# A change to a kernel

A Trainium2 kernel in raw Bass. Each change is traced through the code before it is run; then its result is given, and at the end why.

## The inputs

The reference program's inputs, by name, type and shape:

~~~text
L0_attn_x: float32 [8, 1024, 256]
L0_attn_Wq: float32 [1024, 256]
L0_attn_Wk: float32 [1024, 256]
L0_attn_Wv: float32 [2048, 256]
L0_attn_Wb: float32 [16, 256]
L0_attn_Wa: float32 [16, 256]
L0_attn_A_log: float32 [16]
L0_attn_dt_bias: float32 [16]
L0_attn_Wo: float32 [256, 2048]
L0_attn_conv_q: float32 [1024, 4]
L0_attn_conv_k: float32 [1024, 4]
L0_attn_conv_v: float32 [2048, 4]
L0_ffn_w_gate: int32 [768, 256]
L0_ffn_w_up: int32 [768, 256]
L0_ffn_w_down: int32 [256, 768]
L1_attn_Wqkv: float32 [768, 256]
L1_attn_Wout: float32 [256, 256]
L1_ffn_W_r: float32 [256, 256]
L1_ffn_W_k: float32 [256, 256]
L1_ffn_W_v: float32 [256, 256]
L1_ffn_mu_r: float32 [256]
L1_ffn_mu_k: float32 [256]
~~~

## The kernel

This version passes the check below. Parts that the changes do not touch are left out, as marked.

~~~python
from contextlib import ExitStack
import concourse.bass as bass
from concourse import mybir
F32 = mybir.dt.float32
I32 = mybir.dt.int32
ALU = mybir.AluOpType
ACT = mybir.ActivationFunctionType
AX = mybir.AxisListType.X
P = 128
B, T, D = 8, 1024, 256
G = 512
GROUPS = T // G
NT = G // P
KT = D // P
HID = 768
HT = HID // P
H, DK, DV = 16, 64, 128
PAIRS = H // 2
C = 64
CHUNKS = G // C
SUB = 32
HALF = CHUNKS // 2
CELLS = HALF * PAIRS
TAPS = 4
QK_TILES = 2 * PAIRS
CONV_TILES = QK_TILES + H
AH, HD = 16, 16
BLK = 64
HB = P // HD
LN_EPS = 1e-5
L2_EPS = 1e-6
# ... lines 32 to 39 stand in the diff
    for m in range(HT):
        order += [f"g1{m}"] + {0: ["d0"], 4: ["x0s"]}.get(m, [])
    order += ["k0s", "r0s", "d1", "v0s", "x1s", "k1s", "r1s", "x0a", "q00", "q01", "v1s", "va0", "vd00", "vd01", "x1a"]
    for h in range(2):
        if h == 1:
            order += ["q10", "q11", "va1", "x0u", "vd10", "vd11"]
# ... lines 46 to 52 left out
CONST_COLS = [("ident", P), ("later", P), ("upto", P), ("ones", P), ("upto_s", C), ("ident_s", C)]
CONST_COLS += [("sel", 2 * P), ("ind", 2), ("vmask", 2 * HD), ("amask", BLK), ("hmask", HB)]
CONST_COLS += [("rope", T // P * 2 * HD)]
CONST_AT = {}
# ... lines 57 to 61 left out
def bass_macaron(nc, x_in, w_gate, w_up, w_down, wq, wk, wv, wab, a_log, dt_bias, wo, conv_w,
                 w_qk, w_va, w_out, w_r, w_k, w_v, mu, consts, out):
    ctx = ExitStack()
    with ctx:
        def sb(name, cols, dt=F32):
            return ctx.enter_context(nc.sbuf_tensor(name, [P, cols], dt))
        def sem(name):
            return ctx.enter_context(nc.semaphore(name))
        def v3(ap, a):
            return ap.rearrange("p (a b) -> p a b", a=a)
        def over(ap, n, w):
            return ap.unsqueeze(1).broadcast_to([ap.shape[0], n, w])
        def each(ap, n, w):
            return ap.unsqueeze(2).broadcast_to([ap.shape[0], n, w])
# ... lines 76 to 79 left out
        WQ, WK = WQK2[:, 0:KT * H * DK], WQK2[:, KT * H * DK:2 * KT * H * DK]
        WV = sb("WV", KT * H * DV)
        WAB = sb("WAB", KT * 2 * H)
        WO = sb("WO", H * D)
        CW = sb("CW", CONV_TILES * TAPS)
# ... lines 85 to 94 left out
        def cst(name):
            at, w = CONST_AT[name]
            return CST[:, at:at + w]
        HIST = sb("HIST", CONV_TILES * (TAPS - 1))
# ... lines 99 to 102 left out
        XT = sb("XT", KT * (G + 1))
# ... lines 104 to 108 left out
        KQ = sb("KQ", PAIRS * 2 * G)
        VO = sb("VO", H * G)
        SC = sb("SC", 12300)
        FEAT = 4
        ST = sb("ST", CHUNKS * FEAT * PAIRS)
        NBR = sb("NBR", CHUNKS * PAIRS)
        NBG = sb("NBG", CHUNKS * PAIRS)
        DCR = sb("DCR", CHUNKS * PAIRS)
        CE = sb("CE", 3 * CHUNKS * PAIRS)
# ... lines 118 to 120 left out
        def bank(i):
            return PS[:, i, :]
        def sc(at, n):
            return SC[:, at:at + n]
        AT = sc(0, CHUNKS * PAIRS * C)
        SQ = sc(0, 4 * G)
        VCH = sc(4096, 2048)
        PRE = [sc(6144 + (G + 3) * i, G + 3) for i in range(4)]
        Y = [sc(8204 + G * i, G) for i in range(5)]
        TH = sc(10764, 2 * G)
        CP = sc(2048, 9 * 64)
        FT = sc(11788, NT * FEAT * H)
        GU = sc(11788, G)
        KH = GU
        PT_ALL = WQK2[:, :]
# ... lines 136 to 139 left out
        GAM, DM, DB, DG = (WO[:, 2048 + G * i:2048 + G * i + G] for i in range(4))
# ... lines 141 to 179 left out
        pre_ready = sem("pre_ready")
        halo_ready = sem("halo_ready")
# ... lines 182 to 188 left out
        proj_free = sem("proj_free")
        ssq_ps = sem("ssq_ps")
        kk_ready = sem("kk_ready")
        ft_ready = sem("ft_ready")
        st_ps = sem("st_ps")
        st_ready = sem("st_ready")
        cum_ps = sem("cum_ps")
        cum_ready = sem("cum_ready")
        gdn_ready = sem("gdn_ready")
        gu_ready = sem("gu_ready")
        dg_ready = sem("dg_ready")
        mr_ready = sem("mr_ready")
        decay_ps = sem("decay_ps")
        beta_ps = sem("beta_ps")
        dm_ready = sem("dm_ready")
# ... lines 204 to 212 stand in the diff
        qg_ready = sem("qg_ready")
        gathered = sem("gathered")
        m_loaded = sem("m_loaded")
        sub_done = sem("sub_done")
        spilled = sem("spilled")
# ... lines 218 to 284 left out
        halves = [(0, C), (C, P)]
# ... lines 286 to 290 left out
        def diagonal(half, e, b):
            lo = C * e + SUB * b
# ... lines 293 to 301 left out
        def _(sp):
            for dst, src, _w in ints:
                sp.dma_start(dst, src).then_inc(loaded, 16)
            for dst, src in plain:
                sp.dma_start(dst[:, :], src).then_inc(loaded, 16)
            sp.dma_start(NEGA[:, :], a_log.rearrange("(o h) -> o h", o=1).broadcast_to([P, H])).then_inc(loaded, 16)
            sp.dma_start(DTB[:, :], dt_bias.rearrange("(o h) -> o h", o=1).broadcast_to([P, H])).then_inc(loaded, 16)
            def load(row, p):
                sp.dma_start(v3(XS[p], NT), x_in[bass.ds(row, G), :].rearrange("(t p) d -> p t d", p=P)).then_inc(x_loaded, 16)
            def store(row, p):
                for k in range(2):
                    sp.wait_ge(x_final, 1)
                    sp.sem_inc(x_final, -1)
                    sp.dma_start(out[bass.ds(row + k * 2 * P, 2 * P), :].rearrange("(t p) d -> p t d", p=P),
                                 v3(XS[p][:, 2 * D * k:2 * D * k + 2 * D], 2)).then_inc(stored, 16)
                sp.wait_ge(stored, 32)
                sp.sem_inc(stored, -32)
            def load_qkv():
                for dst, src in ((WQ, wq), (WK, wk), (WV[:, :], wv)):
                    sp.dma_start(dst, src).then_inc(qkv_back, 16)
            def gather(half):
                sp.wait_ge(at_ready, HALF)
                sp.sem_inc(at_ready, -HALF)
# ... lines 325 to 336 left out
            def scatter(half):
# ... lines 338 to 340 left out
                for e in range(2):
                    sp.dma_start(v3(ND[C * e:C * e + SUB, :], CELLS), cell_rows(cells_nat)[e, 0]).then_inc(d_back, 16)
            def inverse_traffic():
                gather(0)
                sp.dma_start(M, cells_in[0]).then_inc(m_loaded, 16)
                gather(1)
                spill()
                sp.dma_start(M, cells_in[1]).then_inc(m_loaded, 16)
# ... lines 349 to 380 left out
        def _(dve):
# ... lines 382 to 392 left out
            def normal(k, x, xn, ready):
                dve.wait_ge(rstd_ready, 1)
                dve.sem_inc(rstd_ready, -1)
                for t in range(2 * k, 2 * k + 2):
                    v.tensor_scalar(xn[:, D * t:D * t + D], x[:, D * t:D * t + D], MVR[:, 2 * t:2 * t + 1],
                                    RSTD[:, t:t + 1], ALU.subtract, ALU.mult).then_inc(ready, 1)
# ... lines 399 to 430 left out
            def tail(p):
# ... lines 432 to 451 left out
                def mix(h, n):
# ... lines 453 to 455 left out
                    xt = v3(XT[:, :], KT)
# ... lines 457 to 464 left out
                    for w, dst, ready in ((0, XR, xr_ready), (1, XK, xk_ready)):
# ... lines 466 to 468 left out
                        i.then_inc(ready, 1)
# ... lines 470 to 481 left out
                def rotate(h, t):
# ... lines 483 to 485 left out
                    at = CONST_AT["rope"][0] + (p * NT + 2 * h + t) * 2 * HD
# ... lines 487 to 497 left out
                def spread(h, t):
# ... lines 499 to 501 left out
                    v.tensor_tensor(out=v3(VBD[:, t * G:t * G + G], 16), in0=v3(ps, 16),
                                    in1=over(cst("vmask"), 16, 2 * HD), op=ALU.mult).then_inc(free, 1)
                def soft(h, i):
# ... lines 505 to 508 left out
                    v.tensor_tensor(out=s, in0=v3(ps, HB), in1=over(cst("amask"), HB, BLK), op=ALU.add).then_inc(free, 1)
# ... lines 510 to 512 left out
                    v.tensor_tensor(out=s, in0=s, in1=each(AMX[:, :], HB, BLK), op=ALU.subtract).then_inc(sc_ready, 1)
                    dve.drain()
                def sums(i):
                    dve.wait_ge(e_ready, 1)
                    dve.sem_inc(e_ready, -1)
                    v.tensor_reduce(AMX[:, :], v3(SCB[i % 2], HB), AX, ALU.add)
                    dve.drain()
                    v.reciprocal(RSUM[:, (i % 2) * HB:(i % 2) * HB + HB], AMX[:, :])
                    dve.drain()
                def scaled(h, i):
# ... lines 523 to 525 left out
                    at = i // 2 * D + i % 2 * P
                    v.tensor_tensor(out=v3(OB[:, at:at + P], HB), in0=v3(ps[:, 0:P], HB),
                                    in1=each(RSUM[:, (i % 2) * HB:(i % 2) * HB + HB], HB, HD), op=ALU.mult).then_inc(free, 1)
# ... lines 529 to 628 left out
            def decay_and_beta():
# ... lines 630 to 658 left out
                v.tensor_tensor(out=ft[:, :, 0, :], in0=p, in1=over(NEGA[:, :], NT, H), op=ALU.mult)
                dve.drain()
            def conv_finish(i):
                dve.wait_ge(cth_ready, 1)
                dve.sem_inc(cth_ready, -1)
                th, y = TH[:, (i % 2) * G:(i % 2) * G + G], Y[i % 5]
                if i < QK_TILES:
                    dst, ready = KQ[:, (i ^ 1) * G:(i ^ 1) * G + G], qk_ready
                    v.scalar_tensor_tensor(dst, th, 1.0, y, ALU.add, ALU.mult).then_inc(ready, 1)
                else:
                    n = i - QK_TILES
                    vch = VCH[:, (n // 2 % 2) * 1024:(n // 2 % 2) * 1024 + 1024]
# ... lines 671 to 678 stand in the diff
                    for j in range(TAPS - 1):
                        op = v.scalar_tensor_tensor(y, pre[:, j:j + G], CW[:, i * TAPS + j:i * TAPS + j + 1], y,
                                                    ALU.mult, ALU.add)
                        if j == 0:
                            op.then_inc(proj_free, 1)
                        if j < TAPS - 2:
# ... lines 685 to 694 stand in the diff
                ssq = v3(bank(4)[:, 0:NT * 2 * H], NT)
                v.tensor_scalar(ft[:, :, 3, :], ssq[:, :, 0:H], 4 * L2_EPS ** 2, RMS_EPS, ALU.max, ALU.mult)
# ... lines 697 to 702 stand in the diff
                dst = ST[:, :].rearrange("p (t r f n) -> p t r f n", t=NT, r=2, f=FEAT)
                for h, (lo, hi) in enumerate(halves):
                    for r in range(2):
                        v.tensor_copy(dst[lo:hi, :, r, :, :], src[lo:hi, r, :, :, :, h])
                dve.drain()
                st = ST[:, :].rearrange("p (c f n) -> p c f n", c=CHUNKS, f=FEAT)
# ... lines 709 to 745 stand in the diff
                vo = VO[:, :].rearrange("p (n t) -> p n t", n=H)
                for m in range(4 * x, 4 * x + 4):
                    i = v.scalar_tensor_tensor(v3(R[:, m * DV:m * DV + DV], 2),
                                               v3(bank(x)[:, (m % 4) * DV:(m % 4) * DV + DV], 2),
                                               NBG[:, c * PAIRS + m:c * PAIRS + m + 1],
                                               vo[:, 2 * m:2 * m + 2, c * C:c * C + C], ALU.mult, ALU.add)
                i.then_inc(r_ready, 1)
            def normalise(c, x):
# ... lines 754 to 756 left out
                v.tensor_tensor(out=v3(ON[:, 512 * x:512 * x + 512], 4), in0=v3(bank(3 + x), 4),
                                in1=each(FR[:, 4 * x:4 * x + 4], 4, DV), op=ALU.mult).then_inc(on_ready, 1)
# ... lines 759 to 767 left out
            def keys(c):
                dve.wait_ge(ktr_ps, 1)
                dve.sem_inc(ktr_ps, -1)
                v.tensor_tensor(out=v3(KH, PAIRS), in0=v3(bank(2), PAIRS),
                                in1=each(DCR[:, c * PAIRS:c * PAIRS + PAIRS], PAIRS, C), op=ALU.mult).then_inc(kh_ready, 1)
            def mean_square(c):
# ... lines 774 to 778 left out
                at = c * FEAT * PAIRS + 3 * PAIRS
                v.scalar_tensor_tensor(MS[:, :], MS[:, :], 1.0 / DV, ST[:, at:at + PAIRS], ALU.mult, ALU.add).then_inc(ms_ready, 1)
                dve.drain()
            def projected(t, x):
                dve.wait_ge(wo_ps, 1)
                dve.sem_inc(wo_ps, -1)
                xt = x[:, t * D:t * D + D]
                v.tensor_tensor(out=xt, in0=xt, in1=bank(2)[:, 0:D], op=ALU.add).then_inc(wo_free, 1)
            def recurrence(p):
                rest = tail(1 - p)
                def fill(n):
                    for _ in range(n):
                        next(rest)
# ... lines 792 to 831 left out
            with dve.Fori(0, B) as b:
                v.memset(S[:, 0:PAIRS * DV], 0.0)
                v.memset(HIST[:, :], 0.0)
                dve.drain()
                for p in range(2):
                    dve.wait_ge(x_loaded, 16)
                    dve.sem_inc(x_loaded, -16)
# ... lines 839 to 848 stand in the diff
        @block.gpsimd
        def _(pool):
            q = nc.gpsimd
            def rstd(k):
                pool.wait_ge(var_ready, 1)
# ... lines 854 to 856 left out
            def tail():
                def rotated():
                    for t in range(2):
                        pool.wait_ge(rope_ready, 1)
                        pool.sem_inc(rope_ready, -1)
                        cols = slice(t * G, t * G + G)
                        q.tensor_tensor(out=QKR[:, cols], in0=QKR[:, cols], in1=RB[:, cols], op=ALU.add).then_inc(qkr_ready, 1)
                def masked_keys(i):
# ... lines 865 to 867 left out
                    for r in range(2):
                        n = (i % 2) * 2 + r
                        at = i % 2 * HG + (2 * (i // 2) + r) * BLK
                        q.tensor_tensor(out=v3(KM[:, n * G:n * G + G], HB), in0=over(KTT[:, at:at + BLK], HB, BLK),
                                        in1=each(cst("hmask"), HB, BLK), op=ALU.mult).then_inc(km_ready, 1)
# ... lines 873 to 918 left out
                    yield
                    rstd(h)
                    yield
                yield
                yield
# ... lines 924 to 955 stand in the diff
                    w = SUB - 1 - j
                    tmp = v3(TMP[:, 0:j * w], j)
                    q.tensor_tensor(out=tmp, in0=each(cells[:, 0:j, j], j, w), in1=over(cells[:, j, j + 1:SUB], j, w),
                                    op=ALU.mult)
                    pool.drain()
                    q.tensor_tensor(out=cells[:, 0:j, j + 1:SUB], in0=cells[:, 0:j, j + 1:SUB], in1=tmp, op=ALU.add)
                    pool.drain()
            def finish_cells():
                q.memset(M[:, 0:SUB * SUB:SUB + 1], 1.0)
# ... lines 965 to 976 stand in the diff
                    fill(FILL[c][0])
                    if c < 3:
                        substitute(1 + 10 * c, 6 + 10 * c)
                    if c < CHUNKS:
                        fill(FILL[c][1])
                    if c < 3:
                        substitute(6 + 10 * c, 11 + 10 * c)
                    if c == 2:
                        finish_cells()
# ... lines 986 to 991 left out
                    fill(FILL[c][2])
# ... lines 993 to 997 left out
            with pool.Fori(0, B * GROUPS) as n:
                for k in (0, 1, 0, 1):
                    rstd(k)
                for i in range(QK_TILES):
                    pre, hist = PRE[i % 4], HIST[:, i * 3:i * 3 + 3]
                    pool.wait_ge(pre_ready, 1)
                    pool.sem_inc(pre_ready, -1)
# ... lines 1005 to 1017 stand in the diff
        @block.scalar
        def _(act):
            a = nc.scalar
            def xt_copy():
                act.wait_ge(xt_ps_act, 1)
                act.sem_inc(xt_ps_act, -1)
                a.activation(XT[:, 1:G + 1], bank(0), ACT.Copy).then_inc(xt_act, 1)
            def ffn():
                xt_copy()
                for m in range(HT):
# ... lines 1028 to 1030 left out
                    a.activation(FTH[:, s * G:s * G + G], bank(2 + s), ACT.Tanh, scale=0.5 * W_SCALE).then_inc(th_ready, 1)
            def tail():
                def transposed(name):
# ... lines 1034 to 1037 left out
                    a.activation(v3(XT[:, :], KT)[:, :, 1 + HG * h:1 + HG * h + HG], v3(ps, KT), ACT.Copy).then_inc(free, 1)
                    act.drain().then_inc(txs_ready if name[2] in "su" else txt_ready, 1)
                def gate(h, m):
# ... lines 1041 to 1044 left out
                    a.activation(TTH[:, s * HG:s * HG + HG], ps[:, 0:HG], ACT.Tanh, scale=0.5 * W_SCALE).then_inc(tth_ready, 1)
                def squared(h, n):
# ... lines 1047 to 1055 left out
                    a.activation(RT, ps, ACT.Tanh, scale=0.5).then_inc(free, 1)
                    act.drain().then_inc(ka_ready, 1)
                def values_t(h):
# ... lines 1059 to 1061 left out
                    a.activation(VTOK, ps, ACT.Copy).then_inc(free, 1)
                    act.drain().then_inc(vtok_ready, 1)
                def exponent(i):
# ... lines 1065 to 1067 left out
                    a.activation(s, s, ACT.Exp, scale=HD ** -0.5).then_inc(e_ready, 1)
                    act.drain().then_inc(p_ready, 1)
                def weights_t(h, i):
# ... lines 1071 to 1073 left out
                    a.activation(PT[i % 2], ps, ACT.Copy).then_inc(free, 1)
# ... lines 1075 to 1103 left out
                for h in range(2):
# ... lines 1105 to 1111 left out
                    for k, dst in enumerate((QT, KTT)):
# ... lines 1113 to 1115 left out
                        a.activation(dst, ps, ACT.Copy).then_inc(free, 1)
# ... lines 1117 to 1135 left out
                    a.activation(OT, ps, ACT.Copy).then_inc(free, 1)
# ... lines 1137 to 1147 left out
            def tanh_of(i):
                act.wait_ge(conv_ready, 1)
                act.sem_inc(conv_ready, -1)
                a.activation(TH[:, (i % 2) * G:(i % 2) * G + G], Y[i % 5], ACT.Tanh,
                             scale=0.5).then_inc(cth_ready, 1)
            def square(i):
                act.wait_ge(qk_ready, 1)
                act.sem_inc(qk_ready, -1)
                a.activation(SQ[:, (i % 4) * G:(i % 4) * G + G], KQ[:, (i ^ 1) * G:(i ^ 1) * G + G],
                             ACT.Square).then_inc(sq_ready, 1)
            def v_copy(n):
                dst = VO[:, :].rearrange("p (n v c t) -> p n v c t", n=PAIRS, v=2, c=CHUNKS)
# ... lines 1160 to 1188 stand in the diff
                for lo, _hi in halves:
                    i = a.activation(QP[lo + SUB:lo + C, y * G:y * G + G], ps[lo + SUB:lo + C, :], ACT.Copy)
                i.then_inc(qp_ready, 1)
            def inverse_t(k, y, ps):
                at = v3(AT[:, k * CELLS * C:(k + 1) * CELLS * C], CELLS)
                act.wait_ge(ti_ps, 1)
                act.sem_inc(ti_ps, -1)
                for lo, _hi in halves:
                    i = a.activation(at[lo:lo + SUB, 16 * y:16 * y + 16, SUB:C], v3(ps[lo:lo + SUB, :], 16), ACT.Copy)
                i.then_inc(ti_ready, 1)
            def recurrence():
                rest = tail()
                def fill(n):
                    for _ in range(n):
                        next(rest)
                def output(c, x):
                    act.wait_ge(ot_ps, 1)
                    act.sem_inc(ot_ps, -1)
                    a.activation(VO[:, :].rearrange("p (n t) -> p n t", n=H)[:, 8 * x:8 * x + 8, c * C:c * C + C],
                                 v3(bank(2), 8), ACT.Copy).then_inc(ot_free, 1)
# ... lines 1209 to 1217 left out
                for c in range(CHUNKS):
# ... lines 1219 to 1226 left out
                    for x in range(2):
                        act.wait_ge(u_ps, 1)
                        act.sem_inc(u_ps, -1)
                        a.activation(US[c % 2][:, 512 * x:512 * x + 512], bank(x), ACT.Copy).then_inc(u_ready, 1)
# ... lines 1231 to 1239 left out
                    fill(FILL[c][2])
# ... lines 1241 to 1245 left out
                square_out(CHUNKS - 1, 1)
                fill(FILL[CHUNKS][0])
                fill(FILL[CHUNKS][1])
                output(CHUNKS - 1, 0)
                fill(FILL[CHUNKS][2])
# ... lines 1251 to 1276 stand in the diff
                ffn()
                xt_copy()
                act.wait_ge(z_ready, 1)
                act.sem_inc(z_ready, -1)
# ... lines 1281 to 1296 stand in the diff
        @block.tensor
        def _(pe):
            def mm(out_, l, r, start=True, stop=True):
                return nc.tensor.matmul(out_, l, r, start=start, stop=stop)
            def tr(out_, in_):
                return nc.tensor.matmul(out_, in_, ident, is_transpose=True, start=True, stop=True)
            def xt(k, lo=0, n=G):
                return XT[:, k * (G + 1) + 1 + lo:k * (G + 1) + 1 + lo + n]
            def transposes():
                for t in range(NT):
# ... lines 1307 to 1339 left out
            def tail():
# ... lines 1341 to 1389 left out
                def scores(h, i):
                    ps = claim(f"sc{h}{i}")
                    for r in range(2):
                        pe.wait_ge(km_ready, 1)
                        pe.sem_inc(km_ready, -1)
                        n, at = (i % 2) * 2 + r, i % 2 * HG + (2 * (i // 2) + r) * BLK
# ... lines 1396 to 1404 left out
                def weighted(h, i):
# ... lines 1406 to 1408 left out
                    for n in range(4):
                        for r in range(2):
                            at = (2 * (i // 2) + r) * D + (i % 2 * 4 + n) * 2 * HD
# ... lines 1412 to 1544 left out
            def after_conv(i):
                if i < QK_TILES:
                    pe.wait_ge(sq_ready, 1)
                    pe.sem_inc(sq_ready, -1)
                    for t in range(NT):
                        col = t * 2 * H + (i % 2) * H + i // 2 * 2
                        j = mm(bank(4)[:, col:col + 2], SQ[:, (i % 4) * G + t * P:(i % 4) * G + t * P + P], cst("ind"))
                    if i == QK_TILES - 1:
                        j.then_inc(ssq_ps, 1)
                    return
                pe.wait_ge(vch_ready, 1)
                pe.sem_inc(vch_ready, -1)
                n = (i - QK_TILES) // 2
                if (i - QK_TILES) % 2 == 0:
                    return
                if n >= 1:
                    pe.wait_ge(b56_free, 2)
# ... lines 1562 to 1568 stand in the diff
                for t in range(NT):
                    for k in range(KT):
# ... lines 1571 to 1599 stand in the diff
                for n, w in enumerate(("upto", "later", "ones")):
# ... lines 1601 to 1628 stand in the diff
                    for lo, _hi in halves:
                        i = mm(ps[lo + SUB:lo + C, (m % 16) * SUB:(m % 16) * SUB + SUB],
                               AT[lo:lo + SUB, at + SUB:at + C], ND[lo:lo + SUB, m * SUB:m * SUB + SUB])
                i.then_inc(qp_ps, 1)
            def inverse_t(half, y, ps):
                for m in range(16 * y, 16 * y + 16):
                    at = (half * CELLS + m) * C
                    for lo, _hi in halves:
                        i = mm(ps[lo:lo + SUB, (m % 16) * SUB:(m % 16) * SUB + SUB],
                               QP[lo + SUB:lo + C, m * SUB:m * SUB + SUB], AT[lo + SUB:lo + C, at + SUB:at + C])
                        if half == 0 and m == 0 and lo == 0:
                            i.then_inc(nd_free, 1)
                i.then_inc(ti_ps, 1)
            def recurrence():
                rest = tail()
                def fill(n):
                    for _ in range(n):
                        next(rest)
# ... lines 1647 to 1715 left out
                pe.wait_ge(qg_ready, 1)
                pe.sem_inc(qg_ready, -1)
# ... lines 1718 to 1791 left out
                projected(NT - 1)
# ... lines 1793 to 1799 left out
            pe.sem_inc(w_ready, -1)
            with pe.Fori(0, B * GROUPS) as n:
                ffn()
                transposes()
                xt_both()
# ... lines 1805 to 1814 stand in the diff
            for _ in tail():
                pass
def make_constants(np):
    f = np.float32
    p = np.arange(P)
    same = (p[:, None] // C) == (p[None, :] // C)
    r, col = p % C, np.arange(C)
    parts = {
        "ident": np.eye(P),
        "later": same & (r[:, None] > r[None, :]),
        "upto": same & (r[:, None] <= r[None, :]),
        "ones": same,
        "upto_s": r[:, None] <= col[None, :],
# ... lines 1828 to 1877 left out
~~~

## The check

Each version is built for the chip and then run in the instruction-level simulator with its race detector on. The run must end, and the outputs must be finite and agree with the reference within bounds. A version can fail by a data race, a semaphore race, a deadlock, NaN or inf, wrong values, a read of memory that it has not written, or a refusal by the build. The simulator fills memory that was never written with NaN and refuses most reads of bytes that still belong to an earlier tile.

## Change 1, to the kernel above

~~~diff
--- before.py
+++ after.py
@@ -32,8 +32,9 @@
 RMS_EPS = 1e-6
 W_SCALE = 1.0 / 127.0
 HG = G // 2
-FILL_FIRST = 6
-FILL = [(2, 2, 2)] * (CHUNKS - 2) + [(1, 1, 1)] * 3
+FILL_FIRST = 11
+FILL = [(2, 2, 2)] * 5 + [(1, 1, 1)] * 3 + [(1, 0, 0)]
+PREP = QK_TILES + 5
 def tail_ring():
     order = ["x0f", "x1f"]
     order += [f"g0{m}" for m in range(HT)]
@@ -204,9 +205,9 @@
         gam_ready = sem("gam_ready")
         gam_bank = sem("gam_bank")
         gam_free = sem("gam_free")
-        gam_used = sem("gam_used")
         kq_ps = sem("kq_ps")
         gram_free = sem("gram_free")
+        exp_read = sem("exp_read")
         at_ready = sem("at_ready")
         prep_used = sem("prep_used")
         dm_free = sem("dm_free")
@@ -671,8 +672,11 @@
                     dst = vch.rearrange("p (c h t) -> p c h t", c=CHUNKS, h=2)[:, :, n % 2, :]
                     v.scalar_tensor_tensor(dst, v3(th, CHUNKS), 1.0, v3(y, CHUNKS), ALU.add,
                                            ALU.mult).then_inc(vch_ready, 1)
-            def projections(tiles):
-                for i in tiles:
+            def projections():
+                for i in range(CONV_TILES):
+                    c = i - PREP
+                    if 0 <= c - 1 < CHUNKS:
+                        grams(c - 1)
                     y, pre = Y[i % 5], PRE[i % 4]
                     dve.wait_ge(halo_ready, 1)
                     dve.sem_inc(halo_ready, -1)
@@ -685,10 +689,18 @@
                             dve.drain()
                         else:
                             op.then_inc(conv_ready, 1)
-                    if i > tiles[0]:
+                    if i > 0:
                         conv_finish(i - 1)
-                conv_finish(tiles[-1])
-            def scalars():
+                    if i == QK_TILES + 2:
+                        norms()
+                    if i == QK_TILES + 3:
+                        by_chunk()
+                    if i == QK_TILES + 4:
+                        decayed()
+                    if 0 <= c < CHUNKS:
+                        masks(c)
+                conv_finish(CONV_TILES - 1)
+            def norms():
                 ft = FT[:, :].rearrange("p (t f h) -> p t f h", t=NT, f=FEAT)
                 dve.wait_ge(ssq_ps, 1)
                 dve.sem_inc(ssq_ps, -1)
@@ -697,6 +709,7 @@
                 v.tensor_scalar(cp(0), ssq[:, :, H:2 * H], 4 * L2_EPS ** 2, None, ALU.max)
                 dve.drain()
                 v.reciprocal(cp(8), cp(0)).then_inc(kk_ready, 1)
+            def by_chunk():
                 dve.wait_ge(st_ps, 1)
                 dve.sem_inc(st_ps, -1)
                 src = bank(7).rearrange("p (r t f n h) -> p r t f n h", r=2, t=NT, f=FEAT, h=2)
@@ -709,37 +722,41 @@
                 v.scalar_tensor_tensor(v3(NBR[:, :], CHUNKS), st[:, :, 1, :], -1.0, st[:, :, 2, :],
                                        ALU.mult, ALU.mult).then_inc(st_ready, 1)
                 dve.drain().then_inc(gdn_ready, 1)
+            def decayed():
+                st = ST[:, :].rearrange("p (c f n) -> p c f n", c=CHUNKS, f=FEAT)
                 dve.wait_ge(cum_ready, 1)
                 dve.sem_inc(cum_ready, -1)
                 v.tensor_tensor(out=NBG[:, :], in0=CE[:, 0:64], in1=NBR[:, :], op=ALU.mult)
                 v.tensor_tensor(out=v3(DCR[:, :], CHUNKS), in0=v3(CE[:, 64:128], CHUNKS), in1=st[:, :, 2, :],
                                 op=ALU.mult).then_inc(gdn_ready, 1)
-            def prepare():
-                for c in range(CHUNKS):
-                    dve.wait_ge(dm_ready, 1)
-                    dve.sem_inc(dm_ready, -1)
-                    dve.wait_ge(mr_ready, 1)
-                    dve.sem_inc(mr_ready, -1)
-                    v.tensor_tensor(out=DM, in0=DM, in1=DB, op=ALU.mult)
-                    dve.wait_ge(beta_ps, 1)
-                    dve.sem_inc(beta_ps, -1)
-                    dve.drain()
-                    v.tensor_tensor(out=DB, in0=DM, in1=bank(3), op=ALU.mult)
-                    dve.drain()
-                    for x in range(2):
-                        dve.wait_ge(kq_ps, 1)
-                        dve.sem_inc(kq_ps, -1)
-                        ps = bank(4 + 2 * (c % 2) + x).rearrange("p (n k t) -> p n k t", n=4, k=2)
-                        at = c * G + x * 4 * C
-                        ns = slice(4 * x, 4 * x + 4)
-                        v.tensor_tensor(out=v3(PT_ALL[:, at:at + 4 * C], 4), in0=ps[:, :, 1, :], in1=v3(DM, PAIRS)[:, ns],
+            def masks(c):
+                dve.wait_ge(dm_ready, 1)
+                dve.sem_inc(dm_ready, -1)
+                dve.wait_ge(mr_ready, 1)
+                dve.sem_inc(mr_ready, -1)
+                v.tensor_tensor(out=DM, in0=DM, in1=DB, op=ALU.mult)
+                dve.wait_ge(beta_ps, 1)
+                dve.sem_inc(beta_ps, -1)
+                dve.drain()
+                v.tensor_tensor(out=DB, in0=DM, in1=bank(7), op=ALU.mult)
+                dve.drain()
+            def grams(c):
+                for x in range(2):
+                    dve.wait_ge(kq_ps, 1)
+                    dve.sem_inc(kq_ps, -1)
+                    ps = bank(5 + x).rearrange("p (n k t) -> p n k t", n=4, k=2)
+                    at = c * G + x * 4 * C
+                    ns = slice(4 * x, 4 * x + 4)
+                    v.tensor_tensor(out=v3(PT_ALL[:, at:at + 4 * C], 4), in0=ps[:, :, 1, :], in1=v3(DM, PAIRS)[:, ns],
+                                    op=ALU.mult)
+                    i = v.tensor_tensor(out=v3(AT[:, at:at + 4 * C], 4), in0=ps[:, :, 0, :], in1=v3(DB, PAIRS)[:, ns],
                                         op=ALU.mult)
-                        i = v.tensor_tensor(out=v3(AT[:, at:at + 4 * C], 4), in0=ps[:, :, 0, :], in1=v3(DB, PAIRS)[:, ns],
-                                            op=ALU.mult)
-                    i.then_inc(at_ready, 1)
-                    dve.drain().then_inc(gram_free, 1)
-                    dve.drain().then_inc(prep_used, 1)
-                    dve.drain().then_inc(dm_free, 1)
+                    if x == 0:
+                        i.then_inc(gram_free, 1)
+                i.then_inc(at_ready, 1)
+                dve.drain().then_inc(gram_free, 1)
+                dve.drain().then_inc(prep_used, 1)
+                dve.drain().then_inc(dm_free, 1)
             def right_side(c, x):
                 dve.wait_ge(ks_ps, 1)
                 dve.sem_inc(ks_ps, -1)
@@ -839,10 +856,7 @@
                     first_ffn(XS[p])
                     xt_copy()
                     decay_and_beta()
-                    projections(range(QK_TILES))
-                    scalars()
-                    prepare()
-                    projections(range(QK_TILES, CONV_TILES))
+                    projections()
                     recurrence(p)
             for _ in tail(1):
                 pass
@@ -924,32 +938,6 @@
                 yield
                 yield
                 yield
-            def prepare():
-                def scaled_query(c):
-                    qc = KQ[:, :].rearrange("p (n k t) -> p n k t", n=PAIRS, k=2)[:, :, 1, c * C:c * C + C]
-                    q.tensor_tensor(out=qc, in0=qc, in1=v3(GAM, PAIRS), op=ALU.mult).then_inc(gam_free, 1)
-                for c in range(CHUNKS):
-                    st = c * (FEAT * PAIRS)
-                    if c >= 1:
-                        pool.wait_ge(gam_ready, 1)
-                        pool.sem_inc(gam_ready, -1)
-                    q.tensor_tensor(out=v3(GU, PAIRS), in0=each(ST[:, st:st + PAIRS], PAIRS, C),
-                                    in1=over(cst("upto_s"), PAIRS, C), op=ALU.mult).then_inc(gu_ready, 1)
-                    if c >= 1:
-                        pool.wait_ge(prep_used, 1)
-                        pool.sem_inc(prep_used, -1)
-                    q.tensor_tensor(out=v3(DG, PAIRS), in0=each(NBR[:, c * PAIRS:c * PAIRS + PAIRS], PAIRS, C),
-                                    in1=over(cst("ident_s"), PAIRS, C), op=ALU.mult).then_inc(dg_ready, 1)
-                    q.tensor_tensor(out=v3(DB, PAIRS), in0=each(ST[:, st + 2 * PAIRS:st + 3 * PAIRS], PAIRS, C),
-                                    in1=over(cst("upto_s"), PAIRS, C), op=ALU.mult).then_inc(mr_ready, 1)
-                    if c >= 1:
-                        scaled_query(c - 1)
-                pool.wait_ge(gam_ready, 1)
-                pool.sem_inc(gam_ready, -1)
-                pool.wait_ge(prep_used, 1)
-                pool.sem_inc(prep_used, -1)
-                scaled_query(CHUNKS - 1)
-                pool.drain().then_inc(qg_ready, 1)
             cells = M.rearrange("p (j i) -> p j i", j=SUB)
             def substitute(first, last):
                 for j in range(first, last):
@@ -965,12 +953,54 @@
                 pool.drain()
                 q.tensor_copy(v3(TMP, SUB), M.rearrange("p (j i) -> p i j", j=SUB))
                 pool.drain().then_inc(sub_done, 1)
+            def prepare():
+                def scaled_query(c):
+                    qc = KQ[:, :].rearrange("p (n k t) -> p n k t", n=PAIRS, k=2)[:, :, 1, c * C:c * C + C]
+                    q.tensor_tensor(out=qc, in0=qc, in1=v3(GAM, PAIRS), op=ALU.mult).then_inc(gam_free, 1)
+                def sums(c):
+                    st = c * (FEAT * PAIRS)
+                    q.tensor_tensor(out=v3(GU, PAIRS), in0=each(ST[:, st:st + PAIRS], PAIRS, C),
+                                    in1=over(cst("upto_s"), PAIRS, C), op=ALU.mult).then_inc(gu_ready, 1)
+                    if c == 0:
+                        pool.wait_ge(gdn_ready, 1)
+                        pool.sem_inc(gdn_ready, -1)
+                    q.tensor_tensor(out=v3(DG, PAIRS), in0=each(NBR[:, c * PAIRS:c * PAIRS + PAIRS], PAIRS, C),
+                                    in1=over(cst("ident_s"), PAIRS, C), op=ALU.mult).then_inc(dg_ready, 1)
+                def scales(c):
+                    st = c * (FEAT * PAIRS)
+                    q.tensor_tensor(out=v3(DB, PAIRS), in0=each(ST[:, st + 2 * PAIRS:st + 3 * PAIRS], PAIRS, C),
+                                    in1=over(cst("upto_s"), PAIRS, C), op=ALU.mult).then_inc(mr_ready, 1)
+                pool.wait_ge(gdn_ready, 1)
+                pool.sem_inc(gdn_ready, -1)
+                sums(0)
+                scales(0)
+                for c in range(CHUNKS):
+                    pool.wait_ge(gam_ready, 1)
+                    pool.sem_inc(gam_ready, -1)
+                    if c + 1 < CHUNKS:
+                        sums(c + 1)
+                    pool.wait_ge(prep_used, 1)
+                    pool.sem_inc(prep_used, -1)
+                    scaled_query(c)
+                    if c + 1 < CHUNKS:
+                        scales(c + 1)
+                    if c == HALF:
+                        pool.wait_ge(m_loaded, 16)
+                        pool.sem_inc(m_loaded, -16)
+                    if c >= HALF:
+                        substitute(4 * (c - HALF) + 1, 4 * (c - HALF) + 5)
+                pool.drain().then_inc(qg_ready, 1)
             def recurrence():
                 rest = tail()
                 def fill(n):
                     for _ in range(n):
                         next(rest)
-                fill(FILL_FIRST)
+                for k in range(FILL_FIRST):
+                    fill(1)
+                    if 1 <= k < 8:
+                        substitute(15 + 2 * k, 17 + 2 * k)
+                    if k == 7:
+                        finish_cells()
                 pool.wait_ge(m_loaded, 16)
                 pool.sem_inc(m_loaded, -16)
                 for c in range(CHUNKS + 1):
@@ -1005,13 +1035,7 @@
                     q.tensor_copy(pre[:, 0:3], hist)
                     pool.drain()
                     q.tensor_copy(hist, pre[:, G:G + 3]).then_inc(halo_ready, 1)
-                pool.wait_ge(gdn_ready, 2)
-                pool.sem_inc(gdn_ready, -2)
                 prepare()
-                pool.wait_ge(m_loaded, 16)
-                pool.sem_inc(m_loaded, -16)
-                substitute(1, SUB - 1)
-                finish_cells()
                 recurrence()
             for _ in tail():
                 pass
@@ -1160,29 +1184,25 @@
                 for k in range(2):
                     act.wait_ge(vt_ps, 1)
                     act.sem_inc(vt_ps, -1)
-                    src = bank(5 + k).rearrange("p (c v t) -> p v c t", c=CHUNKS // 2, v=2)
+                    src = bank(3 + k).rearrange("p (c v t) -> p v c t", c=CHUNKS // 2, v=2)
                     for e in range(2):
                         i = a.activation(dst[:, n, e, 4 * k:4 * k + 4, :], src[:, e, :, :], ACT.Copy, scale=0.5)
                     i.then_inc(b56_free, 1)
-            def prepare():
-                for c in range(CHUNKS):
-                    if c >= 1:
-                        act.wait_ge(dm_free, 1)
-                        act.sem_inc(dm_free, -1)
-                    act.wait_ge(decay_ps, 1)
-                    act.sem_inc(decay_ps, -1)
-                    a.activation(DM, bank(c % 2), ACT.Exp).then_inc(dm_ready, 1)
-                    if c >= 1:
-                        act.wait_ge(gam_free, 1)
-                        act.sem_inc(gam_free, -1)
-                    act.wait_ge(gam_bank, 1)
-                    act.sem_inc(gam_bank, -1)
-                    a.activation(GAM, bank(2), ACT.Exp).then_inc(gam_ready, 1)
-                act.drain().then_inc(gam_used, 1)
-                act.wait_ge(dm_free, 1)
-                act.sem_inc(dm_free, -1)
-                act.wait_ge(gam_free, 1)
-                act.sem_inc(gam_free, -1)
+            def exponents(c):
+                if c >= 1:
+                    act.wait_ge(dm_free, 1)
+                    act.sem_inc(dm_free, -1)
+                act.wait_ge(decay_ps, 1)
+                act.sem_inc(decay_ps, -1)
+                a.activation(DM, bank(5), ACT.Exp).then_inc(dm_ready, 1)
+                act.drain().then_inc(exp_read, 1)
+                if c >= 1:
+                    act.wait_ge(gam_free, 1)
+                    act.sem_inc(gam_free, -1)
+                act.wait_ge(gam_bank, 1)
+                act.sem_inc(gam_bank, -1)
+                a.activation(GAM, bank(6), ACT.Exp).then_inc(gam_ready, 1)
+                act.drain().then_inc(exp_read, 1)
             def inverse_q(y, ps):
                 act.wait_ge(qp_ps, 1)
                 act.sem_inc(qp_ps, -1)
@@ -1251,26 +1271,42 @@
                 output(CHUNKS - 1, 1)
                 for _ in rest:
                     pass
-            def projections(tiles):
-                for i in range(tiles[0], tiles[-1] + 5):
-                    if i <= tiles[-1]:
+            def projections():
+                for i in range(CONV_TILES + 5):
+                    if i < CONV_TILES:
                         act.wait_ge(proj_ps, 1)
                         act.sem_inc(proj_ps, -1)
                         pre, hist = PRE[i % 4], HIST[:, i * 3:i * 3 + 3]
-                        a.activation(Y[i % 5], bank(i % 4), ACT.Copy, scale=CW[:, i * TAPS + 3:i * TAPS + 4])
+                        ps = bank(i % 4 if i < QK_TILES else i % 3)
+                        a.activation(Y[i % 5], ps, ACT.Copy, scale=CW[:, i * TAPS + 3:i * TAPS + 4])
                         if i < QK_TILES:
-                            a.activation(pre[:, 3:3 + G], bank(i % 4), ACT.Copy).then_inc(pre_ready, 1)
+                            a.activation(pre[:, 3:3 + G], ps, ACT.Copy).then_inc(pre_ready, 1)
                         else:
                             a.activation(pre[:, 0:3], hist, ACT.Copy)
-                            a.activation(pre[:, 3:3 + G], bank(i % 4), ACT.Copy)
+                            a.activation(pre[:, 3:3 + G], ps, ACT.Copy)
                             act.drain()
-                            a.activation(hist, bank(i % 4)[:, G - 3:G], ACT.Copy).then_inc(halo_ready, 1)
-                    if tiles[0] < i <= tiles[-1] + 1:
+                            a.activation(hist, ps[:, G - 3:G], ACT.Copy).then_inc(halo_ready, 1)
+                    if 0 < i <= CONV_TILES:
                         tanh_of(i - 1)
-                    if i < QK_TILES + 2 and i >= 2 and tiles[0] == 0:
+                    if 2 <= i < QK_TILES + 2:
                         square(i - 2)
+                    if i == QK_TILES + 2:
+                        act.wait_ge(kk_ready, 1)
+                        act.sem_inc(kk_ready, -1)
+                        a.activation(FT[:, :].rearrange("p (t f h) -> p t f h", t=NT, f=FEAT)[:, :, 2, :],
+                                     v3(CP[:, 8 * 64:9 * 64], NT), ACT.Sqrt).then_inc(ft_ready, 1)
+                    if i == QK_TILES + 4:
+                        act.wait_ge(cum_ps, 1)
+                        act.sem_inc(cum_ps, -1)
+                        a.activation(CE[:, :], bank(7)[:, 0:192], ACT.Exp).then_inc(cum_ready, 1)
                     if i >= QK_TILES + 5 and (i - QK_TILES - 5) % 2 == 0:
                         v_copy((i - QK_TILES - 5) // 2)
+                    if 0 <= i - PREP < CHUNKS:
+                        exponents(i - PREP)
+                act.wait_ge(dm_free, 1)
+                act.sem_inc(dm_free, -1)
+                act.wait_ge(gam_free, 1)
+                act.sem_inc(gam_free, -1)
             act.wait_ge(loaded, 16 * N_LOADS)
             a.activation(NEGA[:, :], NEGA[:, :], ACT.Exp).then_inc(nega_ready, 1)
             with act.Fori(0, B * GROUPS) as n:
@@ -1281,16 +1317,7 @@
                 a.activation(CP[:, 2 * 64:3 * 64], CP[:, 1 * 64:2 * 64], ACT.Exp).then_inc(u_exp, 1)
                 a.activation(v3(CP[:, 3 * 64:4 * 64], NT), v3(bank(7)[:, 0:NT * 2 * H], NT)[:, :, H:2 * H],
                              ACT.Tanh, scale=0.5).then_inc(u_exp, 1)
-                projections(range(QK_TILES))
-                act.wait_ge(kk_ready, 1)
-                act.sem_inc(kk_ready, -1)
-                a.activation(FT[:, :].rearrange("p (t f h) -> p t f h", t=NT, f=FEAT)[:, :, 2, :],
-                             v3(CP[:, 8 * 64:9 * 64], NT), ACT.Sqrt).then_inc(ft_ready, 1)
-                act.wait_ge(cum_ps, 1)
-                act.sem_inc(cum_ps, -1)
-                a.activation(CE[:, :], bank(7)[:, 0:192], ACT.Exp).then_inc(cum_ready, 1)
-                prepare()
-                projections(range(QK_TILES, CONV_TILES))
+                projections()
                 recurrence()
             for _ in tail():
                 pass
@@ -1562,7 +1589,7 @@
                     pe.sem_inc(b56_free, -2)
                 vch = VCH[:, (n % 2) * 1024:(n % 2) * 1024 + 1024]
                 for c in range(CHUNKS):
-                    j = tr(bank(5 + c // 4)[:, (c % 4) * P:(c % 4) * P + P], vch[:, c * P:c * P + P])
+                    j = tr(bank(3 + c // 4)[:, (c % 4) * P:(c % 4) * P + P], vch[:, c * P:c * P + P])
                     if c % 4 == 3:
                         j.then_inc(vt_ps, 1)
             def decay_inputs():
@@ -1571,29 +1598,45 @@
                         i = mm(bank(7)[:, t * 2 * H:t * 2 * H + 2 * H], xt(k, t * P, P), WAB[:, k * 2 * H:k * 2 * H + 2 * H],
                                k == 0, k == KT - 1)
                 i.then_inc(ab_ps, 1)
-            def projections(tiles):
-                for i in tiles:
-                    if i >= tiles[0] + 4:
+            def projections():
+                for i in range(CONV_TILES):
+                    c = i - PREP
+                    if 4 <= i <= QK_TILES:
                         after_conv(i - 4)
-                        pe.wait_ge(proj_free, 1)
-                        pe.sem_inc(proj_free, -1)
+                    if i >= 4:
+                        n = 2 if i == QK_TILES else 1
+                        pe.wait_ge(proj_free, n)
+                        pe.sem_inc(proj_free, -n)
                     if i < QK_TILES:
-                        w, n, m = (WQ, WK)[i % 2], H * DK, i // 2
+                        w, n, m, ps = (WQ, WK)[i % 2], H * DK, i // 2, bank(i % 4)
                     else:
-                        w, n, m = WV, H * DV, i - QK_TILES
+                        w, n, m, ps = WV, H * DV, i - QK_TILES, bank(i % 3)
                     for k in range(KT):
-                        j = mm(bank(i % 4), w[:, k * n + m * P:k * n + m * P + P], xt(k), k == 0, k == KT - 1)
+                        j = mm(ps, w[:, k * n + m * P:k * n + m * P + P], xt(k), k == 0, k == KT - 1)
                     j.then_inc(proj_ps, 1)
-                for i in tiles[-4:]:
-                    pe.wait_ge(proj_free, 1)
-                    pe.sem_inc(proj_free, -1)
+                    if 0 <= c - 1 < CHUNKS:
+                        grams(c - 1)
+                    if i >= QK_TILES:
+                        after_conv(i - 3)
+                    if i == QK_TILES + 3:
+                        by_chunk()
+                    if i == QK_TILES + 4:
+                        sums()
+                    if 0 <= c < CHUNKS:
+                        decays(c)
+                pe.wait_ge(gram_free, 2)
+                pe.sem_inc(gram_free, -2)
+                pe.wait_ge(proj_free, 3)
+                pe.sem_inc(proj_free, -3)
+                for i in range(CONV_TILES - 3, CONV_TILES):
                     after_conv(i)
-            def scalars():
+            def by_chunk():
                 pe.wait_ge(ft_ready, 1)
                 pe.sem_inc(ft_ready, -1)
                 for r in range(2):
                     i = mm(bank(7)[:, r * 256:r * 256 + 256], cst("sel")[:, r * P:r * P + P], FT[:, :])
                 i.then_inc(st_ps, 1)
+            def sums():
                 pe.wait_ge(st_ready, 1)
                 pe.sem_inc(st_ready, -1)
                 logs = ST[:, :].rearrange("p (c f n) -> p c f n", c=CHUNKS, f=FEAT)[:, :, 0, :]
@@ -1601,28 +1644,29 @@
                     i = mm(bank(7)[:, n * 64:n * 64 + 64], cst(w), logs)
                 i.then_inc(cum_ps, 1)
             kq = KQ[:, :].rearrange("p (n k t) -> p n k t", n=PAIRS, k=2)
-            def prepare():
-                for c in range(CHUNKS):
-                    if c >= 2:
-                        pe.wait_ge(gram_free, 1)
-                        pe.sem_inc(gram_free, -1)
-                    pe.wait_ge(gu_ready, 1)
-                    pe.sem_inc(gu_ready, -1)
-                    mm(bank(c % 2), cst("later"), GU).then_inc(decay_ps, 1)
-                    mm(bank(2), cst("ones"), GU).then_inc(gam_bank, 1)
-                    pe.wait_ge(dg_ready, 1)
-                    pe.sem_inc(dg_ready, -1)
-                    mm(bank(3), cst("ones"), DG).then_inc(beta_ps, 1)
-                    for x in range(2):
-                        for m in range(4 * x, 4 * x + 4):
-                            for lo, hi in halves:
-                                i = mm(bank(4 + 2 * (c % 2) + x)[lo:hi, (m % 4) * P:(m % 4) * P + P],
-                                       kq[lo:hi, m, 0, c * C:c * C + C], kq[lo:hi, m, :, c * C:c * C + C])
-                        i.then_inc(kq_ps, 1)
-                pe.wait_ge(gram_free, 2)
-                pe.sem_inc(gram_free, -2)
-                pe.wait_ge(gam_used, 1)
-                pe.sem_inc(gam_used, -1)
+            def decays(c):
+                pe.wait_ge(gu_ready, 1)
+                pe.sem_inc(gu_ready, -1)
+                if c >= 1:
+                    pe.wait_ge(gram_free, 1)
+                    pe.sem_inc(gram_free, -1)
+                mm(bank(5), cst("later"), GU).then_inc(decay_ps, 1)
+                pe.wait_ge(dg_ready, 1)
+                pe.sem_inc(dg_ready, -1)
+                if c >= 1:
+                    pe.wait_ge(gram_free, 1)
+                    pe.sem_inc(gram_free, -1)
+                mm(bank(7), cst("ones"), DG).then_inc(beta_ps, 1)
+                mm(bank(6), cst("ones"), GU).then_inc(gam_bank, 1)
+            def grams(c):
+                for x in range(2):
+                    pe.wait_ge(exp_read, 1)
+                    pe.sem_inc(exp_read, -1)
+                    for m in range(4 * x, 4 * x + 4):
+                        for lo, hi in halves:
+                            i = mm(bank(5 + x)[lo:hi, (m % 4) * P:(m % 4) * P + P],
+                                   kq[lo:hi, m, 0, c * C:c * C + C], kq[lo:hi, m, :, c * C:c * C + C])
+                    i.then_inc(kq_ps, 1)
             def inverse_q(half, y, ps):
                 for m in range(16 * y, 16 * y + 16):
                     at = (half * CELLS + m) * C
@@ -1805,10 +1849,7 @@
                 pe.wait_ge(qkv_back, 48)
                 pe.sem_inc(qkv_back, -48)
                 decay_inputs()
-                projections(range(QK_TILES))
-                scalars()
-                prepare()
-                projections(range(QK_TILES, CONV_TILES))
+                projections()
                 pe.wait_ge(b56_free, 2)
                 pe.sem_inc(b56_free, -2)
                 recurrence()
~~~

### Trace

1. Hunks in order.
- Constants: `FILL_FIRST` 6 to 11, a new `FILL`, and `PREP = QK_TILES + 5` = 21.
- Semaphores: `gam_used` goes, `exp_read` comes.
- DVE: one `projections()` over 32 tiles, with `norms` at 18, `by_chunk` at 19, `decayed` at 20, `masks(c)` at 21+c and `grams(c)` at 22+c. Grams use banks 5 and 6, beta uses bank 7.
- Pool: `prepare` now runs j = 1..16 of the first substitution; the rest moves into the first fills.
- ACT: `v_copy` reads banks 3 and 4; `exponents(c)` reads banks 5 and 6; one loop of 37 trips.
- PE: V tiles go to banks `i % 3`, transposes to 3 and 4, decay, beta and gamma to 5, 7 and 6, with `grams` and `decays` interleaved.
- Main bodies: the separate QK, scalars, prepare and V phases become one call.

2. Fill counts. Before: 6 + 6·6 + 3·3 = 51. After: 11 + 5·6 + 3·3 + 1 = 51. The tail is advanced equally far in total, and `FILL` still has 9 entries for c = 0..8. The tail bodies are mostly left out.

3. Substitution ranges. In `prepare`, c = 4..7 gives [1,5), [5,9), [9,13), [13,17). In the fills, k = 1..7 gives [17,19) up to [29,31). Together j = 1..30, equal to the former `substitute(1, SUB - 1)`. The pool waits `m_loaded` at c = 4 after `prep_used` of chunk 4, when `at_ready` has had at least 4 increments, as `gather(0)` needs. The aliases of M and TMP and the rest of SP's queue are not printed, so nothing rests on them.

4. `proj_free` counts. For i = 4..15 one each: 12. At i = 16 two: 14, so tiles 0..13 are released; bank 16 % 3 = 1 last held tile 13. At i = 17, 15 released, and bank 2 held tile 14. At i = 18, 16 released, and bank 0 held tile 12. At i = 19, 17 released, and bank 1 held tile 16. At i = 31, 29; the closing wait of 3 makes 32. These banks are safe.

5. Could the first V transpose overwrite bank 4 while `norms` reads the sums of squares? It is issued by `after_conv(17)` at PE trip 20. PE trip 19 has `by_chunk`, which waits `ft_ready`; ACT posts that after `kk_ready`, posted after the drained reads of bank 4. The `ft_ready` wait closes it.

6. Banks 5, 6, 7 for chunk c. PE writes decay to 5, beta to 7, gamma to 6. `grams` waits one `exp_read` for each of 5 and 6, both posted by ACT drains after the reads. The next decay waits one `gram_free` for bank 5, posted by the x = 0 `AT` product; bank 7 and bank 6 wait the second, posted by a DVE drain after all reads. Count: 7·2 consumed in the loop plus 2 at the end = 16. At c = 0, bank 7 waits `dg_ready`, and the pool's second `gdn_ready` wait puts it after ACT's read of `cum`.

7. GU, DG, DB, DM and GAM. The pool rewrites GU and DG after `gam_ready(c)`; the gamma matmul is last on PE, and matmuls complete in program order, so both earlier reads are over. DB waits `prep_used`, DM `dm_free`, GAM `gam_free` (8 increments, 7 + 1 waits each). AT occupies columns 0..4095 of SC and VCH starts at 4096, so no new overlap arises there; SQ and CP are finished with by DVE trip 22.

8. Cycle check at a middle trip, i = 25, c = 4. PE `grams(3)` needs ACT trip 24; DVE `grams(3)` needs PE trip 25; PE `decays(4)` needs DVE's start of trip 25; ACT `exponents(4)` needs `dm_free(3)` from that same start; DVE `masks(4)` ends the chain. `v_copy(2)` needs transposes from PE trip 24. No circular wait is visible.

9. The seam between QK and V tiles. `halo_ready` has two producers: for i < 16 the pool's `q.tensor_copy(hist, pre[:, G:G + 3]).then_inc(halo_ready, 1)`, and for i >= 16 ACT's `a.activation(hist, ps[:, G - 3:G], ACT.Copy).then_inc(halo_ready, 1)`. DVE consumes both with `dve.wait_ge(halo_ready, 1)`. Does anything order ACT's increment for tile 16 after the pool's for tile 15?

10. In the version before, it did: ACT left the QK phase and waited `kk_ready`, which DVE posted after finishing all 16 QK tiles, before starting tile 16. That wait is now at ACT trip 18.

11. Run by hand. ACT trip 15 posts `pre_ready` for tile 15, then `tanh_of(14)` (DVE has done tile 14), then `square(13)`. Trip 16 waits `proj_ps` of tile 16; PE needed only `proj_free` of tiles up to 13 and `after_conv(12)`. ACT copies Y[1], fills PRE[0], drains and posts `halo_ready`. Its wait on `conv_ready` of tile 15 is in `tanh_of(15)`, after that increment. Meanwhile the pool may still be between `pre_ready` and its two copies for tile 15.

12. Could a DVE line separate them? DVE at tile 15 waits for value 1 and nothing else; DVE's progress at tile 15 does not gate ACT's tile 16 increment. So the wait for tile 15 can be met by either increment. If ACT's meets it, DVE reads `pre[:, 0:3]` of PRE[3] unordered with the pool's copy. The engines are independent processors that meet only through semaphores, as the Trainium skill's architecture page says, so the pool's usual earliness orders nothing.

13. Other shared counters: `gdn_ready`, `gram_free` and `exp_read` each have one producing engine, and their waits follow its order. Only `halo_ready` mixes two engines at a seam whose separating wait moved.

14. Weighing: banks, ring buffers and the wait cycle hold in the printed lines. The one fault is `halo_ready` at tiles 15 and 16: a wait that increments of two unordered engines can meet. The unordered halo read is its consequence and ranks after it. The forecast is that the race detector reports a semaphore race in the first group.

Verdict before the run: it fails with a semaphore race (chance of passing: 9 in 100).

### Result

The version failed with a semaphore race.

~~~text
SemaphoreRace: Activation (I-4323) increments semaphore 124:halo_ready from 0 to 1 and is not ordered after DVE (I-668)'s wait for it >= 1, which can be met by Pool (I-3645) (incremented it to 1) and also by this update: on hardware the wait may pass after either.
~~~

## Trying a fix

Steps 9 to 12 found it: Activation's I-4323 is the tile 16 `halo_ready` increment, Pool's I-3645 the one for tile 15, and DVE's I-668 the tile 15 wait. Activation must pass a DVE signal sent after that wait; `conv_ready` of tile 15 is one.

~~~diff
--- before.py
+++ after.py
@@ -1283,9 +1283,11 @@
                             a.activation(pre[:, 3:3 + G], ps, ACT.Copy).then_inc(pre_ready, 1)
                         else:
+                            if i == QK_TILES:
+                                tanh_of(i - 1)
                             a.activation(pre[:, 0:3], hist, ACT.Copy)
                             a.activation(pre[:, 3:3 + G], ps, ACT.Copy)
                             act.drain()
                             a.activation(hist, ps[:, G - 3:G], ACT.Copy).then_inc(halo_ready, 1)
-                    if 0 < i <= CONV_TILES:
+                    if 0 < i <= CONV_TILES and i != QK_TILES:
                         tanh_of(i - 1)
                     if 2 <= i < QK_TILES + 2:
~~~

`tanh_of(15)` now waits `conv_ready` of tile 15 before Activation posts tile 16, so DVE has already passed the contested wait. Tile 15 needs only `pre_ready` and the earlier tanh results, all posted before, so no cycle arises, and the counts stay the same. The remaining risk is a second fault behind this one, in the aliases of `M` and `TMP` or the left-out tail, whose fills the change redistributes. Chance of passing: 77 in 100.

The patched version passed the check.

The run confirms that posting tile 16's `halo_ready` after `conv_ready` of tile 15 removes the race and that the moved `tanh_of(15)` brings no deadlock; the patched version was not run on a chip. It cures the fault but adds more order than needed: the two copies into PRE[0] also wait for DVE's taps of tile 15, an overlap at one trip given up. A semaphore for the V tiles alone would avoid that. Nor must the signal come from DVE, as the try has it: an Activation increment ordered after Pool's increment for tile 15 is safe as well, since that is the one the contested wait counts.

## Why change 1 failed

The deciding rule is the message's: "on hardware the wait may pass after either". That engines meet only through semaphores is what the Trainium skill's architecture page states. Before the change the order came from the `kk_ready` wait between the two phases, which DVE posted only after all 16 QK tiles. A chip can be harmed (not run): with Pool late, DVE could read `pre[:, 0:3]` of PRE[3] before Pool fills it.

The trace in hindsight. Steps 9 to 12 decided it, and they hold: the two producers, the `kk_ready` wait moved to trip 18, and the run of trips 15 and 16. Recounted: 51 fills on both sides; j = 1..30; `proj_free` 14 at trip 16, 29 at trip 31 and 32 at the end; `gram_free` 14 + 2 = 16; first V transpose at PE trip 20. The patched version leaves the bank reuse and the other counters of step 13 as they were. The cycle of step 8 is untouched too, since only trip 16 changes. Those doubts are settled for the check only. Steps 2 and 3 left the tail bodies and the aliases of M and TMP open, since their lines are not printed.

To carry over. When two phases are merged into one loop and different engines increment the same semaphore in each, check that some wait still orders the second engine's first increment after the consumer's last wait on the first engine's, or after the first engine's last increment, which that wait counts; here the removed phase boundary carried it.
